# A change to a kernel

A Trainium2 kernel in raw Bass. Each change is traced through the code before it is run; then its result is given, and at the end why.

## The inputs

The reference program's inputs, by name, type and shape:

~~~text
L0_attn_x: float32 [4, 512, 128]
L0_attn_qkv_w: float32 [384, 128]
L0_attn_proj_w: float32 [128, 128]
L0_attn_proj_b: float32 [128]
L0_attn_slopes: float32 [16]
L0_ffn_w1_w: float32 [512, 128]
L0_ffn_w1_s: float32 [512]
L0_ffn_w2_w: float32 [512, 128]
L0_ffn_w2_s: float32 [512]
L0_ffn_h1_w: float32 [512, 512]
L0_ffn_h1_s: float32 [512]
L0_ffn_h2_w: float32 [512, 512]
L0_ffn_h2_s: float32 [512]
L0_ffn_w3_w: float32 [128, 512]
L0_ffn_w3_s: float32 [128]
L1_attn_ln_w: float32 [128]
L1_attn_ln_b: float32 [128]
L1_attn_proj_W: float32 [128, 128]
L1_attn_proj_b: float32 [128]
L1_attn_fconv_W: float32 [128, 128]
L1_attn_fconv_b: float32 [128]
L1_attn_bconv_W: float32 [128, 128]
L1_attn_bconv_b: float32 [128]
L1_attn_deltaBC_W: float32 [96, 128]
L1_attn_dt_W: float32 [128, 64]
L1_attn_dt_b: float32 [128]
L1_attn_A_log: float32 [128, 16]
L1_attn_D: float32 [128]
L1_ffn_w_router: float32 [8, 128]
L1_ffn_w_gate: float32 [256, 128]
L1_ffn_w_down: float32 [8, 128, 256]
L2_attn_Mq: float32 [128, 512]
L2_attn_Mk: float32 [128, 512]
L2_attn_Mv: float32 [128, 128]
L2_ffn_r1_w: float32 [64, 134]
L2_ffn_r1_b: float32 [64]
L2_ffn_r2_w: float32 [32, 64]
L2_ffn_w_up: float32 [32, 512, 128]
L2_ffn_w_down: float32 [32, 128, 256]
L2_ffn_a_up: float32 [16, 256, 128]
L2_ffn_a_down: float32 [16, 128, 128]
L3_attn_w_q: float32 [128, 128]
L3_attn_w_k: float32 [128, 128]
L3_attn_w_v: float32 [128, 128]
L3_attn_w_o: float32 [128, 128]
L3_ffn_gate_weight: float32 [8, 128]
L3_ffn_W1: float32 [8, 128, 512]
L3_ffn_b1: float32 [8, 512]
L3_ffn_W2: float32 [8, 512, 128]
L3_ffn_b2: float32 [8, 128]
L3_ffn_Ws1: float32 [128, 512]
L3_ffn_bs1: float32 [512]
L3_ffn_Ws2: float32 [512, 128]
L3_ffn_bs2: float32 [128]
~~~

## The kernel

This version passes the check below. Parts that the changes do not touch are left out, as marked.

~~~python
import concourse.bass as bass
from concourse import mybir
from contextlib import ExitStack
import numpy as np
F32 = mybir.dt.float32
BF16 = mybir.dt.bfloat16
I32 = mybir.dt.int32
U32 = mybir.dt.uint32
ALU = mybir.AluOpType
ACT = mybir.ActivationFunctionType
AX = mybir.AxisListType
B = 4
N = 512
T = B * N
C = 128
P = 128
TT = T // P
LN_EPS = 1e-5
START = 1
def cols(i, size=N):
    return bass.ds(i * size, size)
def spread(ap, size):
    return ap.unsqueeze(2).to_broadcast([ap.shape[0], ap.shape[1], size])
class Core:
# ... lines 25 to 28 left out
        self.norm_sems = [self.sem(f"norm_{n}") for n in ("centred", "square", "var", "logvar", "rstd")]
    def sb(self, ctx, name, shape, dt=F32):
        return ctx.enter_context(self.nc.sbuf_tensor(name, shape, dt))
    def ps(self, ctx, name, shape, dt=F32):
        return ctx.enter_context(self.nc.psum_tensor(name, shape, dt))
    def sem(self, name, software_dma=False):
        ctx = self.ctx if self.stage_ctx is None else self.stage_ctx
        handle = ctx.enter_context(self.nc.semaphore(name))
        if not software_dma:
            self.unstarted.append(handle)
        self.stage_sems.append(handle)
        return handle
    def flag(self, name):
        return self.sem(name, software_dma=True)
    def block(self):
        if self.unstarted:
            for handle in self.unstarted:
                self.nc.gpsimd.nop().then_inc(handle, START)
            self.unstarted = []
            self.nc.all_engine_barrier()
        return self.nc.Block()
# ... lines 50 to 55 left out
                def _(pool):
                    for handle in self.stage_sems:
                        pool.sem_clear(handle)
        self.stage_ctx = None
def layernorm_stage(core, xT, tag, out=None, prefetch=None, wide_range=False):
    out = xT if out is None else out
    nc = core.nc
    centred_ready, square_ready, var_ready, logvar_ready, rstd_ready = core.norm_sems
# ... lines 64 to 66 left out
        square = core.sb(mem, f"{tag}_sq", [P, T])
        logvar = core.sb(mem, f"{tag}_lv", [P, T])
        rstd = core.sb(mem, f"{tag}_rs", [P, T])
        centred = core.ps(mem, f"{tag}_ps_centred", [P, T])
        var = core.ps(mem, f"{tag}_ps_var", [P, T])
        block = mem.enter_context(core.block())
        @block.sync
        def _(sp):
            if prefetch:
                prefetch(sp)
        @block.tensor
        def _(pe):
            def variance(i):
                pe.wait_ge(square_ready, START + done + i + 1)
                nc.tensor.matmul(var[:, cols(i)], core.avg[:, :], square[:, cols(i)],
                                 start=True, stop=True).then_inc(var_ready, 1)
            for i in range(B):
                nc.tensor.matmul(centred[:, cols(i)], core.centre[:, :], xT[:, cols(i)],
                                 start=True, stop=True).then_inc(centred_ready, 1)
                if i > 0:
                    variance(i - 1)
            variance(B - 1)
# ... lines 89 to 121 left out
        def _(dve):
            for i in range(B):
                dve.wait_ge(rstd_ready, START + done + i + 1)
                nc.vector.tensor_tensor(out[:, cols(i)], centred[:, cols(i)], rstd[:, cols(i)], ALU.mult)
HEADS = 16
HD = C // HEADS
QT = N // P
KT = N // P
# ... lines 130 to 132 left out
STACK = HD * SLICES
GROUP = 4
GROUPS = HEADS // GROUP
ALL_GROUPS = B * GROUPS
HEAD_PAIRS = HEADS // 2
VPAD = 32
VWIDE = 16
LEAST_ROWS = 3
WINDOW = N + (QT - 1) * P
LEAST_AT = 96
PAIRS_OF_TILES = QT - 1
LOWER_ROWS = LEAST_ROWS + 9 * PAIRS_OF_TILES
HALF_AT = 64
# ... lines 146 to 157 left out
def attention_stage(core, A, xT, tag, alibi, first):
    nc = core.nc
    with ExitStack() as mem:
        M = {"wqkv": core.sb(mem, f"{tag}_wqkv", [C, 5, C]),
# ... lines 162 to 183 left out
    def flag(name):
        return core.flag(f"{tag}_{name}")
# ... lines 186 to 193 left out
    loaded = [flag(f"stack{g}_loaded") for g in range(GROUPS)]
# ... lines 195 to 207 left out
    sums_ready = flag("sums")
# ... lines 209 to 287 left out
        block = mem.enter_context(core.block())
# ... lines 289 to 616 left out
            def then(instruction):
                instruction.then_inc(slope_step, 1)
                done[0] += 1
                dve.wait_ge(slope_step, done[0])
# ... lines 621 to 723 left out
                def then(instruction):
                    instruction.then_inc(split_step, 1)
                    done[0] += 1
                    wait(pool, split_step, done[0])
# ... lines 728 to 799 left out
        block = mem.enter_context(core.block())
# ... lines 801 to 811 left out
            def hidden(layer, src, ready):
                for m in range(HT):
                    for k in range(HT):
                        last = nc.tensor.matmul(hid_ps[m][:, :], wh[:, layer, k, m * P:(m + 1) * P], src[:, k, :],
                                                start=(k == 0), stop=(k == HT - 1))
                    last.then_inc(ready, 1)
# ... lines 818 to 885 left out
BRANCHES = 2
STATES = 16
DT_RANK = 64
BC = 2 * STATES
# ... lines 890 to 899 left out
        sb = lambda name, shape, dt=F32: core.sb(mem, f"s_{name}", shape, dt)
# ... lines 901 to 916 left out
        square = sb("sq", [C, N])
# ... lines 918 to 935 left out
        loaded = core.flag("s_loaded")
# ... lines 937 to 942 left out
        square_ready = core.flag("s_square")
# ... lines 944 to 989 left out
        b_ps = core.ps(mem, "s_b_ps", [C, BRANCHES, N])
        c_ps = core.ps(mem, "s_c_ps", [C, BRANCHES, N])
        y_ps = core.ps(mem, "s_y_ps", [C, N])
        prep = core.ps(mem, "s_prep", [P, N])
        block = mem.enter_context(core.block())
# ... lines 995 to 1002 left out
        def _(sp):
            for j in range(B):
                wait(sp, summed, STATES * (j - 1))
                for n in range(BC_PARTS):
                    wait(sp, part_ready, BC_PARTS * j + n + 1)
                    for r in range(BRANCHES):
                        sp.dma_start(bc_parts[n * BC:(n + 1) * BC, j % 2, r, :],
                                     parts[r * BC:(r + 1) * BC, n, :]).then_inc(placed, 16)
# ... lines 1011 to 1272 left out
EXPERTS = 8
# ... lines 1274 to 1282 left out
        iota = core.sb(mem, "m_iota", [P, TT, EXPERTS])
# ... lines 1284 to 1295 left out
def moe_route(core, xT, wr, tri, ones, iota, loaded, combine):
    nc = core.nc
    E = EXPERTS
    logits_ready = core.sem("m_logits")
    shifted_ready = core.sem("m_shifted")
# ... lines 1301 to 1304 left out
    with ExitStack() as mem:
        most = core.sb(mem, "m_most", [P, TT])
# ... lines 1307 to 1312 left out
        second = core.sb(mem, "m_second", [P, TT, E])
# ... lines 1314 to 1316 left out
        logits_ps = core.ps(mem, "m_logits_ps", [P, TT, E])
        prefix_ps = core.ps(mem, "m_prefix_ps", [P, TT, E])
        totals_ps = core.ps(mem, "m_totals_ps", [P, TT, E])
        block = mem.enter_context(core.block())
        @block.tensor
        def _(pe):
            pe.wait_ge(loaded, START + 64)
            for t in range(TT):
                last = nc.tensor.matmul(logits_ps[:, t, :], xT[:, t * P:(t + 1) * P], wr[:, :], start=True, stop=True)
            last.then_inc(logits_ready, 1)
            pe.wait_ge(mask_ready, START + 1)
            nc.tensor.matmul(prefix_ps[:, :, :], tri[:, :], mask[:, :, :], start=True, stop=True)
            nc.tensor.matmul(totals_ps[:, :, :], ones[:, :], mask[:, :, :], start=True,
                             stop=True).then_inc(counts_ready, 1)
        @block.scalar
        def _(act):
            act.wait_ge(shifted_ready, START + 1)
            nc.scalar.activation(gates[:, :, :], shifted[:, :, :], ACT.Exp).then_inc(exp_ready, 1)
# ... lines 1335 to 1337 left out
            def then(instruction):
                instruction.then_inc(step, 1)
                done[0] += 1
                dve.wait_ge(step, START + done[0])
# ... lines 1342 to 1375 left out
def moe_experts(core, xT, wg, wd, loaded, combine):
    nc = core.nc
    E = EXPERTS
# ... lines 1379 to 1385 left out
    turned = core.sem("m_turned")
# ... lines 1387 to 1394 left out
        block = mem.enter_context(core.block())
# ... lines 1396 to 1421 left out
        def _(act):
            with act.Fori(0, B) as i:
                act.wait_ge(y_ready, START + NT * i)
                for m in range(MOE_HT):
                    act.wait_ge(hid_ps_ready, START + MOE_HT * i + m + 1)
                    nc.scalar.activation(hid[:, m, :], hid_ps[m][:, :], ACT.Silu).then_inc(hid_ready, 1)
# ... lines 1428 to 1448 left out
QK = 64
VD = C // QH
HTOK = N // QH
Q_UNITS = QH * HTOK // P
Q_PAIRS = Q_UNITS // 2
Q_SLOTS = QH * Q_PAIRS
Q_GROUPS = B * Q_SLOTS
Q_HEADS = B * QH
# ... lines 1457 to 1459 left out
def query_softmax_stage(core, A, xT):
    nc = core.nc
    loaded = core.flag("q_loaded")
    mean_ready = core.flag("q_mean")
    centred_ready = core.flag("q_centred")
    square_ready = core.flag("q_square")
# ... lines 1466 to 1482 left out
    with ExitStack() as mem:
# ... lines 1484 to 1486 left out
        centred = core.sb(mem, "q_xc", [C, N])
        square = core.sb(mem, "q_sq", [C, N])
# ... lines 1489 to 1494 left out
        most = core.sb(mem, "q_most_sb", [P, Q_GROUPS, 2])
        sums = core.sb(mem, "q_sums", [P, Q_HEADS, Q_UNITS])
# ... lines 1497 to 1501 left out
        block = mem.enter_context(core.block())
# ... lines 1503 to 1512 left out
        def _(sp):
            for dst, name in ((wqk[:, :, :], "wqk"), (wv[:, :, :], "wv"), (mask[:, :], "mask")):
                sp.dma_start(dst, A[f"q_{name}"]).then_inc(loaded, 16)
            for j in range(B):
                for b in range(Q_UNITS):
                    wait(sp, proj_kept, PROJS * j + b + 1)
                    sp.dma_start(q[QK:P, j % 2, Q_HALF + b, :], q[0:QK, j % 2, b, :]).then_inc(q_copied, 16)
                    sp.dma_start(q[0:QK, j % 2, Q_HALF + b, :], q[QK:P, j % 2, b, :]).then_inc(q_copied, 16)
        @block.tensor
        def _(pe):
            def prepare(j, s):
                if s == 0:
                    wait(pe, v_kept, j)
                    nc.tensor.matmul(p_ps[:, :], core.avg[:, :], xT[:, cols(j)], start=True,
                                     stop=True).then_inc(mean_ready, 1)
                if s == 2:
                    wait(pe, square_ready, j + 1)
# ... lines 1530 to 1548 left out
            def scores(g):
# ... lines 1550 to 1557 left out
                for e in range(2):
                    rows = slice(e * QK, (e + 1) * QK)
# ... lines 1560 to 1574 left out
            wait(pe, loaded, 48)
# ... lines 1576 to 1586 left out
        def _(act):
            def prepare(j, s):
                if s == 2:
                    wait(act, var_ready, j + 1)
                    nc.scalar.activation(logvar[:, :], p_ps[:, :], ACT.Ln,
                                         bias=core.eps[:, 0:1]).then_inc(logvar_ready, 1)
                    wait(act, logvar_ready, j + 1)
                    nc.scalar.activation(rstd[:, :], logvar[:, :], ACT.Exp, scale=-0.5).then_inc(rstd_ready, 1)
                if s == 4 + PROJS:
                    wait(act, v_ps_ready, j + 1)
                    nc.scalar.activation(v[:, j % 2, :, :, :],
                                         p_ps[:, :].rearrange("p (h u d) -> p u h d", h=QH, u=Q_UNITS),
                                         ACT.Copy).then_inc(v_kept, 1)
# ... lines 1600 to 1602 left out
            for g in range(Q_GROUPS):
# ... lines 1604 to 1607 left out
                for e in range(2):
                    u = 2 * t + e
                    nc.scalar.activation(probs[:, d % Q_RING, u, :], score_banks(g)[:, e, :], ACT.Exp,
                                         bias=most[:, g, e:e + 1],
                                         accum_out=sums[:, d, u:u + 1]).then_inc(probs_ready, 1)
# ... lines 1613 to 1615 left out
        def _(pool):
            def prepare(j, s):
                if s == 1:
                    wait(pool, centred_ready, j + 1)
                    nc.gpsimd.tensor_tensor(square[:, :], centred[:, :], centred[:, :],
                                            ALU.mult).then_inc(square_ready, 1)
# ... lines 1622 to 1639 left out
        def _(dve):
# ... lines 1641 to 1649 left out
            def prepare(j, s):
                if s == 0:
                    wait(dve, mean_ready, j + 1)
                    nc.vector.tensor_tensor(centred[:, :], xT[:, cols(j)], p_ps[:, :],
                                            ALU.subtract).then_inc(centred_ready, 1)
# ... lines 1655 to 1660 left out
            def invert(d):
                wait(dve, probs_ready, Q_UNITS * (d + 1))
                nc.vector.reciprocal(inverse[:, d, :], sums[:, d, :]).then_inc(inverse_ready, 1)
# ... lines 1664 to 1673 left out
            wait(dve, loaded, 48)
            for g in range(Q_GROUPS):
                i, s = divmod(g, Q_SLOTS)
                d, t = divmod(g, Q_PAIRS)
                wait(dve, scores_ready, g + 1)
                nc.vector.tensor_reduce(most[:, g, :], score_banks(g), axis=AX.X, op=ALU.max,
# ... lines 1680 to 1684 left out
                if i + 1 < B:
                    prepare(i + 1, s)
            invert(Q_HEADS - 1)
            add(Q_HEADS // Q_HALF - 1)
X_EXPERTS = 32
X_CAP = T * 5 // (4 * X_EXPERTS)
X_GROUPS = 16
# ... lines 1692 to 1698 stand in the diff
X_ROW = C + 4
X_CHUNKS = P // X_EXPERTS
X_RING = 8
X_GONE = float(4 * T)
def sparse_stage(core, A, xT):
    nc = core.nc
    rows_dram = nc.dram_tensor("x_rows", (T, X_ROW), F32).ap()
    results_dram = nc.dram_tensor("x_results", (2 * T, C), F32).ap()
    w_loaded = core.flag("x_w_loaded")
    r_loaded = core.flag("x_r_loaded")
    rows_stored = core.flag("x_rows_stored")
    results_zeroed = core.flag("x_results_zeroed")
    with ExitStack() as mem:
        wu = core.sb(mem, "x_wu", [C, X_EXPERTS, 2 * X_INTER])
        wd = core.sb(mem, "x_wd", [P, X_EXPERTS, X_INTER // P, C])
        wau = core.sb(mem, "x_wau", [C, X_GROUPS, 2 * P])
        wad = core.sb(mem, "x_wad", [P, X_GROUPS, C])
        iota = core.sb(mem, "x_iota", [P, TT, X_EXPERTS])
        fetch_at = core.sb(mem, "x_fetch_at", [X_CAP, X_EXPERTS], I32)
# ... lines 1718 to 1733 stand in the diff
                                  (wad[:, :, :], "x_wad")):
                    half = dst.shape[1] // 2
                    for n in range(2):
# ... lines 1737 to 1841 stand in the diff
    shifted_ready = core.flag("x_shifted")
    exp_ready = core.flag("x_exp")
    score_ready = core.flag("x_score")
    score_turned = core.flag("x_score_turned")
    payload_ready = core.flag("x_payload")
    lists_ready = core.flag("x_lists")
    lists_turned = core.flag("x_lists_turned")
    step = core.flag("x_step")
    with ExitStack() as mem:
        zero = core.sb(mem, "x_zero", [P, C])
        most = core.sb(mem, "x_most", [P, TT])
# ... lines 1853 to 1857 left out
        score = core.sb(mem, "x_score_sb", [P, TT, E])
# ... lines 1859 to 1862 left out
        work = core.sb(mem, "x_work", [P, N])
        listed = core.sb(mem, "x_listed", [P, 2, CAP])
        where = core.sb(mem, "x_where", [P, CAP], U32)
        wheref = core.sb(mem, "x_wheref", [P, CAP])
        merged = core.sb(mem, "x_merged", [E, 2, CH * CAP])
        left = core.sb(mem, "x_left", [E, CH * CAP])
# ... lines 1869 to 1878 stand in the diff
            sp.wait_ge(zeroed, 1)
            for k in range(2):
                sp.dma_start(results_dram[k * T:(k + 1) * T, :].rearrange("(p t) c -> p t c", t=TT),
                             zero[:, :].unsqueeze(1).to_broadcast([P, TT, C])).then_inc(results_zeroed, 16)
            sp.wait_ge(payload_ready, 1)
            sp.dma_start(rows_dram.rearrange("(t p) c -> p t c", p=P), xt[:, :, :]).then_inc(rows_stored, 16)
            sp.wait_ge(results_zeroed, 32)
# ... lines 1886 to 1894 stand in the diff
                last = nc.tensor.transpose(turn_ps[:, j * P:(j + 1) * P], quarters[:, j, :], core.ident[:, :])
            last.then_inc(score_turned, 1)
            pe.wait_ge(lists_ready, 1)
# ... lines 1898 to 1907 stand in the diff
            done = [0]
            def then(instruction):
# ... lines 1910 to 1920 stand in the diff
            then(nc.vector.tensor_tensor(probs[:, :, :], probs[:, :, :], spread(total[:, :], E), ALU.mult))
            for t in range(TT):
                last = nc.vector.max(top[:, t, :], probs[:, t, :])
            then(last)
            for t in range(TT):
                last = nc.vector.max_index(index[:, t, :], top[:, t, :], probs[:, t, :])
            then(last)
            then(nc.vector.tensor_copy(indexf[:, :, :], index[:, :, :]))
            for k in range(2):
                last = nc.vector.tensor_tensor(hits[:, k, :, :], iota[:, :, :], spread(indexf[:, :, k], E),
# ... lines 1931 to 1934 left out
            for c in range(CH):
                some = slice(c * TT // CH, (c + 1) * TT // CH)
                last = nc.vector.scalar_tensor_tensor(out=quarters[:, :, c * E:(c + 1) * E], in0=mask[:, some, :],
                                                      scalar=-1.0, in1=probs[:, some, :], op0=ALU.add, op1=ALU.add)
# ... lines 1939 to 1941 left out
            for k in range(2):
                nc.vector.tensor_tensor(xt[:, :, X_WEIGHT + k], top[:, :, k], total[:, :], ALU.mult)
            nc.vector.tensor_copy(xt[:, :, X_FIRST], indexf[:, :, 0])
            dve.wait_ge(place_loaded, 16)
            nc.vector.tensor_copy(xt[:, :, X_PLACE], place[:, :]).then_inc(payload_ready, 1)
            dve.wait_ge(score_turned, 1)
            then(nc.vector.tensor_copy(work[:, :], turn_ps[:, :]))
            for n in range(CAP // 8):
                some = slice(8 * n, 8 * n + 8)
# ... lines 1951 to 1967 left out
            for n in range(CAP // 8):
                some = slice(8 * n, 8 * n + 8)
# ... lines 1970 to 1978 left out
def sparse_experts(core, xT, rows_dram, results_dram, wu, wd, wau, wad, iota, fetch_at, gone,
                   w_loaded, rows_stored, results_zeroed):
    nc = core.nc
    E, G, CAP = X_EXPERTS, X_GROUPS, X_CAP
    JT = X_INTER // P
    PAIR = E // G
    SOME = 2 * PAIR
    CT = TT // B
    fetched = [core.flag(f"x_fetched{n}") for n in range(X_RING)]
    scattered = [core.flag(f"x_scattered{n}") for n in range(X_RING)]
    turned = core.flag("x_slots_turned")
    kept = core.flag("x_slots_kept")
# ... lines 1991 to 2002 left out
    with ExitStack() as mem:
# ... lines 2004 to 2008 left out
        second = core.sb(mem, "x_second", [CAP, E])
# ... lines 2010 to 2017 left out
        block = mem.enter_context(core.block())
# ... lines 2019 to 2025 left out
        def _(sp):
            for n in range(X_RING):
                sp.wait_ge(scattered[n], 16 * E // X_RING)
            parts = results_dram.rearrange("(k p t) c -> p k t c", k=2, p=P)
            for i in range(B):
                sp.dma_start(y[:, :, i * CT:(i + 1) * CT, :], parts[:, :, i * CT:(i + 1) * CT, :]) \
                    .then_inc(results_loaded[i], 16)
        @block.gpsimd
        def _(pool):
            def fetch(e):
                if e >= X_RING:
                    pool.wait_ge(turned, (e - X_RING) // PAIR + 1)
# ... lines 2038 to 2049 left out
            pool.wait_ge(rows_stored, 16)
            pool.wait_ge(results_zeroed, 32)
# ... lines 2052 to 2058 left out
        def _(pe):
            def turn(g):
                if g >= 2:
                    pe.wait_ge(kept, g - 1)
                for n in range(PAIR):
                    e = PAIR * g + n
                    pe.wait_ge(fetched[e % X_RING], 16 * (e // X_RING + 1))
                    last = nc.tensor.transpose(t_ps[g % 2][:, n * CAP:(n + 1) * CAP], got[:, e % X_RING, 0:C],
                                               core.ident[0:CAP, 0:CAP])
                last.then_inc(turned, 1)
            def up(n):
                g, e = UNITS_ALL[n]
                if e is None:
                    pe.wait_ge(kept, g + 1)
                if n >= 3:
                    pe.wait_ge(act_ready, n - 2)
                first, count = (0, PAIR) if e is None else (e % PAIR, 1)
                src = slotsT[:, g % 2, first * CAP:(first + count) * CAP]
# ... lines 2077 to 2133 left out
        def _(dve):
            done = [0]
            def then(instruction):
                instruction.then_inc(place_step, 1)
                done[0] += 1
                dve.wait_ge(place_step, done[0])
# ... lines 2140 to 2144 left out
            def weigh(q):
                mine = slice(q * SOME, (q + 1) * SOME)
                first = q * SOME % X_RING
                for n in range(SOME):
                    dve.wait_ge(fetched[first + n], 16 * (q * SOME // X_RING + 1))
                rows = got[:, first:first + SOME, :]
# ... lines 2151 to 2174 left out
            for i in range(B):
                dve.wait_ge(results_loaded[i], 16)
                mine = y[:, 0, i * CT:(i + 1) * CT, :]
# ... lines 2178 to 2192 left out
def choice_stage(core, A, xT):
    with ExitStack() as mem:
        M = {"gates": core.sb(mem, "c_gates", [GATE_ROWS, T]),
# ... lines 2196 to 2200 left out
             "kept": core.sb(mem, "c_kept", [C, T])}
# ... lines 2202 to 2208 left out
        loaded = core.sem("c_loaded")
        shared_loaded = core.sem("c_shared_loaded")
        w1, w2, b1, bs2, E = M["w1"], M["w2"], M["b1"], M["bs2"], CH_EXPERTS
# ... lines 2212 to 2223 left out
def choice_route(core, xT, M, wr, tri, ones, ones_b, bits, unit, loaded, shared_loaded):
    nc = core.nc
    E = CH_EXPERTS
    gates, gates_b, w1, w2, b1, bs2, kept = (M[n] for n in ("gates", "gates_b", "w1", "w2", "b1", "bs2", "kept"))
    logits_ready = core.sem("c_logits")
    shifted_ready = core.sem("c_shifted")
# ... lines 2230 to 2247 left out
    with ExitStack() as mem:
        most = core.sb(mem, "c_most", [P, TT])
# ... lines 2250 to 2263 left out
        before = core.sb(mem, "c_before", [P, E])
# ... lines 2265 to 2269 left out
        logits_ps = core.ps(mem, "c_logits_ps", [P, TT, E])
# ... lines 2271 to 2275 left out
        turn_ps = [*up_ps, y_ps, last_ps]
        block = mem.enter_context(core.block())
# ... lines 2278 to 2282 left out
        def _(pe):
# ... lines 2284 to 2298 left out
            def chunk(i):
# ... lines 2300 to 2323 left out
        def _(act):
# ... lines 2325 to 2327 left out
            def chunk(i):
                for m in range(CH_HT):
# ... lines 2330 to 2333 left out
                    nc.scalar.activation(hid[:, m, :], up_ps[m % 2][:, :], ACT.Gelu_apprx_tanh,
                                         bias=b1[:, E, m:m + 1]).then_inc(gelu_ready, 1)
# ... lines 2336 to 2346 left out
        def _(pool):
            nc.gpsimd.memset(gate_parts[:, :, :, :], 0.0).then_inc(padded, 1)
            for i in range(B):
                pool.wait_ge(y_copied, START + i + 1)
                nc.gpsimd.tensor_tensor(kept[:, cols(i)], kept[:, cols(i)], xT[:, cols(i)], ALU.add)
        @block.vector
        def _(dve):
            done = [0]
            def then(instruction):
                instruction.then_inc(step, 1)
                done[0] += 1
                dve.wait_ge(step, START + done[0])
# ... lines 2359 to 2418 left out
            nc.vector.tensor_tensor(gate_parts[:, :, 2, 0:E], scores[:, :, :], middle[:, :, :],
                                    ALU.subtract).then_inc(gate_ready, 1)
            for i in range(B):
                dve.wait_ge(gate_turned, START + TT // B * (i + 1))
                nc.vector.tensor_copy(gates[:, cols(i)], turn_ps[i][0:GATE_ROWS, :]).then_inc(gates_copied, 1)
def choice_experts(core, A, xT, M, w_loaded):
    nc = core.nc
    E = CH_EXPERTS
    gates, gates_b, w1, w2, b1, bs2, kept = (M[n] for n in ("gates", "gates_b", "w1", "w2", "b1", "bs2", "kept"))
    RING = 3
    PER = E * CH_HT
    loaded = core.sem("c_b_loaded")
    up_ready = core.sem("c_up")
    gelu_ready = core.sem("c_gelu")
    spread_ready = core.sem("c_spread")
# ... lines 2434 to 2436 left out
    with ExitStack() as mem:
# ... lines 2438 to 2444 left out
        block = mem.enter_context(core.block())
        @block.sync
        def _(sp):
            for dst, name in ((b2[:, :], "c_b2"), (select[:, :, :], "c_select")):
                sp.dma_start(dst, A[name]).then_inc(loaded, 16)
        @block.tensor
        def _(pe):
            pe.wait_ge(loaded, START + 32)
            pe.wait_ge(w_loaded, START + 32)
            with pe.Fori(0, B) as i:
                def up(e):
# ... lines 2456 to 2462 left out
                    nc.tensor.matmul(g_ps[e % 2][:, :], select[:, e, :], gates_b[:, cols(i)],
                                     start=True, stop=True).then_inc(spread_ready, 1)
# ... lines 2465 to 2480 left out
        def _(act):
            with act.Fori(0, B) as i:
                for e in range(E):
                    for m in range(CH_HT):
                        u = e * CH_HT + m
                        if m == 0:
                            act.wait_ge(gated_ready, START + i * E + max(e - 1, 0))
                        act.wait_ge(up_ready, START + i * PER + u + 1)
                        nc.scalar.activation(hid[:, e % 2, m, :], up_ps[u % RING][:, :], ACT.Gelu_apprx_tanh,
                                             bias=b1[:, e, m:m + 1]).then_inc(gelu_ready, 1)
        @block.vector
        def _(dve):
            with dve.Fori(0, B) as i:
                for e in range(E):
                    dve.wait_ge(spread_ready, START + i * E + e + 1)
                    dve.wait_ge(down_ready, START + i * E + max(e - 1, 0))
                    dve.wait_ge(gelu_ready, START + i * PER + (e + 1) * CH_HT)
                    nc.vector.tensor_tensor(gated[:, e % 2, :, :], hid[:, e % 2, :, :],
                                            g_ps[e % 2][:, :].unsqueeze(1).to_broadcast([P, CH_HT, N]),
                                            ALU.mult).then_inc(gated_ready, 1)
                dve.wait_ge(down_ready, START + (i + 1) * E)
                nc.vector.scalar_tensor_tensor(out=xT[:, cols(i)], in0=y_ps[:, :], scalar=bs2[:, 0:1],
                                               in1=kept[:, cols(i)], op0=ALU.add, op1=ALU.add).then_inc(added, 1)
# ... lines 2504 to 2508 left out
    one = np.stack([cos * scale, sin * scale, cos, sin], 1).astype(np.float32)
# ... lines 2510 to 2515 left out
    L = {}
# ... lines 2517 to 2546 left out
    L = {}
# ... lines 2548 to 2552 left out
def lay_ssm(I):
    L = {}
    S = {k[8:]: a for k, a in I.items() if k.startswith("L1_attn_")}
# ... lines 2556 to 2559 left out
    L["s_cst"] = np.stack([S[n] for n in ("ln_w", "ln_b", "proj_b", "fconv_b", "bconv_b", "dt_b", "D")], 1)
    L["s_alog"] = S["A_log"]
    L["s_minus"] = -np.eye(BRANCHES * BC).astype(mybir.dt.np(BF16))
    rows = np.arange(3 * BC)[:, None, None] % BC == np.arange(BC)[None, :, None]
    L["s_select"] = np.broadcast_to(rows, (3 * BC, BC, P)).astype(mybir.dt.np(BF16))
    return L
def lay_moe(I):
    L = {}
    L["m_wr"] = I["L1_ffn_w_router"].T
    L["m_iota"] = np.broadcast_to(np.arange(EXPERTS, dtype=np.float32), (P, TT, EXPERTS))
    L["m_wg"] = I["L1_ffn_w_gate"].T
    L["m_wd"] = I["L1_ffn_w_down"].transpose(2, 0, 1).reshape(MOE_HT, P, EXPERTS * C).transpose(1, 0, 2)
    return L
def lay_query_softmax(I):
    L = {}
    w = np.stack([I["L2_attn_Mq"], I["L2_attn_Mk"]], 1)
    L["q_wqk"] = w.reshape(C, 2, 2, 4, QK).transpose(0, 1, 3, 2, 4).reshape(C, 2, QH * QK)
    L["q_wv"] = I["L2_attn_Mv"].reshape(C, 2, 2, 2, VD).transpose(0, 3, 2, 1, 4).reshape(C, 2, QK)
    odd = np.arange(C) // VD % 2
    L["q_mask"] = np.stack([1 - odd, odd], 1).astype(np.float32)
    return L
def lay_sparse(I):
    L = {}
    S = {k[7:]: a for k, a in I.items() if k.startswith("L2_ffn_")}
    L["x_wu"] = S["w_up"].transpose(2, 0, 1)
    L["x_wd"] = S["w_down"].reshape(X_EXPERTS, C, X_INTER // P, P).transpose(3, 0, 2, 1)
# ... lines 2586 to 2600 stand in the diff
    return L
def lay_attention3(I):
    L = {}
    half = HD // 2
    angles = np.power(np.float32(10000.0), np.float32(2.0) * np.arange(half, dtype=np.float32) / np.float32(HD))
    L |= lay_attention("a3", I["L3_attn_w_q"], I["L3_attn_w_k"], I["L3_attn_w_v"], I["L3_attn_w_o"],
                       [d ^ 1 for d in range(HD)],
                       rope_tables(angles, ([d // 2 for d in range(HD)], [-1, 1] * half)))
    L["a3_bproj"] = np.zeros((C, 1), np.float32)
    return L
def lay_choice(I):
    L = {}
# ... lines 2613 to 2616 left out
    unit = (1 << shift).astype(np.float32)
    unit[0] = 0.0
    L["c_bits"] = np.broadcast_to(bits.astype(np.int32), (P, SEARCH_STEPS, TRIES))
    L["c_unit"] = np.broadcast_to(unit, (P, SEARCH_STEPS))
    L["c_ones_b"] = np.ones((P, P), mybir.dt.np(BF16))
    L["c_w1"] = np.concatenate([I["L3_ffn_W1"], I["L3_ffn_Ws1"][None]], 0).transpose(1, 0, 2)
    L["c_w2"] = np.concatenate([I["L3_ffn_W2"], I["L3_ffn_Ws2"][None]], 0) \
        .reshape(CH_ALL, CH_HT, P, C).transpose(2, 0, 1, 3)
# ... lines 2625 to 2641 left out
    L = {"x": I["L0_attn_x"].reshape(T, C).T,
         "tri": (np.arange(P)[:, None] <= np.arange(P)[None, :]).astype(np.float32),
         "ones": np.ones((P, P), np.float32)}
    for _, lay in STAGES:
        L |= lay(I)
    return L
def network(nc, A, out):
    with ExitStack() as ctx:
        core = Core(nc, ctx)
        xT = core.sb(ctx, "xT", [C, T])
        core.ident = core.sb(ctx, "ident", [P, P])
        core.avg = core.sb(ctx, "avg", [P, P])
        core.eps = core.sb(ctx, "eps", [P, 1])
        core.one = core.sb(ctx, "one", [P, 1])
        core.centre = core.sb(ctx, "centre", [P, P])
        core.ones_row = core.sb(ctx, "ones_row", [P, N])
        core.x_loaded = core.flag("x_loaded")
        core.more_x_loaded = core.flag("more_x_loaded")
        def load_more_x(sp):
            sp.dma_start(xT[:, N:], A["x"][:, N:]).then_inc(core.more_x_loaded, 16)
        core.load_more_x = load_more_x
        zeroed = core.sem("ident_zeroed")
        with core.block() as block:
            @block.sync
            def _(sp):
                sp.dma_start(xT[:, 0:N], A["x"][:, 0:N]).then_inc(core.x_loaded, 16)
            @block.gpsimd
            def _(pool):
# ... lines 2670 to 2673 left out
                nc.gpsimd.memset(core.centre[:, :], -1.0 / C).then_inc(zeroed, 1)
                nc.gpsimd.memset(core.ident[:, :], 0.0).then_inc(zeroed, 1)
# ... lines 2676 to 2680 left out
        for stage, _ in STAGES:
# ... lines 2682 to 2686 left out
            def _(sp):
                sp.dma_start(out, xT[:, :]).then_inc(stored, 16)
                sp.wait_ge(stored, START + 16)
# ... lines 2690 to 2702 left out
~~~

## The check

Each version is built for the chip and then run in the instruction-level simulator with its race detector on. The run must end, and the outputs must be finite and agree with the reference within bounds. A version can fail by a data race, a semaphore race, a deadlock, NaN or inf, wrong values, a read of memory that it has not written, or a refusal by the build. The simulator fills memory that was never written with NaN and refuses most reads of bytes that still belong to an earlier tile. The race detector takes semaphore waits and drains, with what follows from them, as order. Queue order serves between TensorE's matmuls and transposes, except in the row-tile case below; on another engine it does not order a compute instruction's write after an earlier compute instruction's read, whatever the distance. It also counts as data races, when nothing orders them, two engines on one PSUM bank and 32-partition quadrant, reads included; two matmuls from different row tiles of one tiling mode into one bank and quadrant; and two Pool instructions in which different Q7 cores both read or both write the same 16 partitions, the cores being counted from each operand's start partition. A wait on an engine's compute instruction covers its earlier compute instructions. Most reads of SBUF or PSUM bytes last written under another tensor's name are refused, padding included.

## Change 1, to the kernel above

~~~diff
--- before.py
+++ after.py
@@ -1692,7 +1692,9 @@
 X_INTER = 256
 X_ROUTER = C // 2
 PART_ROWS = 32
-STAT_ROWS = 3 * PART_ROWS
+MEANS_AT, LENGTH_AT, SPREAD_AT = 32, 64, 96
+MEANS = 4
+PICKS = 2 * MEANS + PART_ROWS + 1
 ADAPTER_SCALE = 0.05
 TAKEN = -2.0
 X_FIRST, X_WEIGHT, X_PLACE = C, C + 1, C + 3
@@ -1718,16 +1720,15 @@
         gone = core.sb(mem, "x_gone", [X_CAP, X_EXPERTS])
         with ExitStack() as routing:
             r1x = core.sb(routing, "x_r1x", [C, X_ROUTER])
-            r1s = core.sb(routing, "x_r1s", [STAT_ROWS, X_ROUTER])
-            pick = core.sb(routing, "x_pick", [C, 4, 2])
-            r1b = core.sb(routing, "x_r1b", [X_ROUTER, 1])
-            r2 = core.sb(routing, "x_r2", [X_ROUTER, X_EXPERTS])
+            r1s = core.sb(routing, "x_r1s", [P, X_ROUTER])
+            pick = core.sb(routing, "x_pick", [C, PICKS])
+            r1b = core.sb(routing, "x_r1b", [P, 1])
+            r2 = core.sb(routing, "x_r2", [P, X_EXPERTS])
             chunk = core.sb(routing, "x_chunk", [P, 1])
             xt = core.sb(routing, "x_xt", [P, TT, X_ROW])
-            hT = core.sb(routing, "x_hT", [X_ROUTER, T])
             def load_weights(sp):
                 for dst, name in ((r1x[:, :], "x_r1x"), (r1s[:, :], "x_r1s"), (r1b[:, :], "x_r1b"),
-                                  (pick[:, :, :], "x_pick"), (r2[:, :], "x_r2"), (iota[:, :, :], "x_iota"),
+                                  (pick[:, :], "x_pick"), (r2[:, :], "x_r2"), (iota[:, :, :], "x_iota"),
                                   (chunk[:, :], "x_chunk")):
                     sp.dma_start(dst, A[name]).then_inc(r_loaded, 16)
                 for dst, name in ((wu[:, :, :], "x_wu"), (wau[:, :, :], "x_wau"), (wd[:, :, :, :], "x_wd"),
@@ -1737,105 +1738,32 @@
                         sp.dma_start(dst[:, n * half:(n + 1) * half], A[name][:, n * half:(n + 1) * half]) \
                             .then_inc(w_loaded, 16)
             layernorm_stage(core, xT, "x_ln", prefetch=load_weights)
-            sparse_stats(core, xT, r1x, r1s, r1b, pick, r_loaded, xt, hT)
-            sparse_route(core, A, xt, hT, r2, iota, chunk, r_loaded, fetch_at, gone, rows_dram, results_dram,
-                         rows_stored, results_zeroed)
+            sparse_route(core, A, xT, xt, (r1x, r1s, r1b, pick, r2), iota, chunk, r_loaded, fetch_at, gone, rows_dram,
+                         results_dram, rows_stored, results_zeroed)
         sparse_experts(core, xT, rows_dram, results_dram, wu, wd, wau, wad, iota, fetch_at, gone,
                        w_loaded, rows_stored, results_zeroed)
-def sparse_stats(core, xT, r1x, r1s, r1b, pick, loaded, xt, hT):
-    nc = core.nc
-    turned = core.sem("x_turned")
-    kept = core.sem("x_kept")
-    mean_ready = core.sem("x_mean")
-    centred_ready = core.sem("x_centred")
-    squares_ready = core.sem("x_squares")
-    sizes_ready = core.sem("x_sizes_ready")
-    small_ready = core.sem("x_small")
-    sums_ready = core.sem("x_sums_ready")
-    ends_ready = core.sem("x_ends")
-    ends_turned = core.sem("x_ends_turned")
-    cleared = core.sem("x_stats_cleared")
-    stats_kept = core.sem("x_stats_kept")
-    hidden_ready = core.sem("x_hidden")
-    with ExitStack() as mem:
-        statsT = core.sb(mem, "x_statsT", [STAT_ROWS, T])
-        centred = core.sb(mem, "x_xc", [C, T])
-        squares = core.sb(mem, "x_sq", [C, 2, T])
-        sizes = core.sb(mem, "x_sizes", [C, T])
-        small = core.sb(mem, "x_small_sb", [C, T])
-        ends = core.sb(mem, "x_ends_sb", [P, TT, 2])
-        a_ps = core.ps(mem, "x_a_ps", [P, T])
-        b_ps = core.ps(mem, "x_b_ps", [P, T])
-        block = mem.enter_context(core.block())
-        ENDS, ROOTS, MEANS = (slice(n * PART_ROWS, n * PART_ROWS + 2) for n in range(3))
-        @block.tensor
-        def _(pe):
-            for i in range(B):
-                nc.tensor.matmul(b_ps[:, cols(i)], core.avg[:, :], xT[:, cols(i)], start=True,
-                                 stop=True).then_inc(mean_ready, 1)
-            for t in range(TT):
-                nc.tensor.transpose(a_ps[:, t * P:(t + 1) * P], xT[:, t * P:(t + 1) * P],
-                                    core.ident[:, :]).then_inc(turned, 1)
-            pe.wait_ge(loaded, 16 * 7)
-            pe.wait_ge(centred_ready, START + B)
-            for rows, first, second, ready, value in (
-                    (MEANS, (0, xT[:, :]), (1, small[:, :]), small_ready, 1),
-                    (ROOTS, (2, squares[:, 1, :]), (3, squares[:, 0, :]), squares_ready, 2)):
-                pe.wait_ge(ready, START + value)
-                for i in range(B):
-                    for (n, src), start in ((first, True), (second, False)):
-                        last = nc.tensor.matmul(b_ps[rows, cols(i)], pick[:, n, :], src[:, cols(i)],
-                                                start=start, stop=not start)
-                last.then_inc(sums_ready, 1)
-            pe.wait_ge(ends_ready, START + 1)
-            for t in range(TT):
-                last = nc.tensor.transpose(b_ps[ENDS, t * P:(t + 1) * P], ends[:, t, :], core.ident[:, :])
-            last.then_inc(ends_turned, 1)
-            pe.wait_ge(kept, START + B)
-            pe.wait_ge(stats_kept, START + 3)
-            for i in range(B):
-                nc.tensor.matmul(a_ps[0:X_ROUTER, cols(i)], r1x[:, :], xT[:, cols(i)], start=True, stop=False)
-                nc.tensor.matmul(a_ps[0:X_ROUTER, cols(i)], r1s[:, :], statsT[:, cols(i)], start=False,
-                                 stop=True).then_inc(hidden_ready, 1)
-        @block.scalar
-        def _(act):
-            nc.scalar.activation(sizes[:, :], xT[:, :], ACT.Abs).then_inc(sizes_ready, 1)
-            nc.scalar.activation(squares[:, 1, :], xT[:, :], ACT.Square).then_inc(squares_ready, 1)
-            for i in range(B):
-                act.wait_ge(turned, START + (TT // B) * (i + 1))
-                nc.scalar.activation(xt[:, 4 * i:4 * i + 4, 0:C], a_ps[:, cols(i)].rearrange("p (t c) -> p t c", c=C),
-                                     ACT.Copy).then_inc(kept, 1)
-            act.wait_ge(centred_ready, START + B)
-            nc.scalar.activation(squares[:, 0, :], centred[:, :], ACT.Square).then_inc(squares_ready, 1)
-            act.wait_ge(cleared, START + 1)
-            act.wait_ge(sums_ready, START + 1)
-            nc.scalar.activation(statsT[MEANS, :], b_ps[MEANS, :], ACT.Copy).then_inc(stats_kept, 1)
-            act.wait_ge(sums_ready, START + 2)
-            nc.scalar.activation(statsT[ROOTS, :], b_ps[ROOTS, :], ACT.Sqrt).then_inc(stats_kept, 1)
-            act.wait_ge(loaded, 16 * 7)
-            act.wait_ge(hidden_ready, START + B)
-            nc.scalar.activation(hT[:, :], a_ps[0:X_ROUTER, :], ACT.Gelu, bias=r1b[:, 0:1])
-        @block.gpsimd
-        def _(pool):
-            nc.gpsimd.memset(statsT[:, :], 0.0).then_inc(cleared, 1)
-        @block.vector
-        def _(dve):
-            for i in range(B):
-                dve.wait_ge(mean_ready, START + i + 1)
-                nc.vector.tensor_tensor(centred[:, cols(i)], xT[:, cols(i)], b_ps[:, cols(i)],
-                                        ALU.subtract).then_inc(centred_ready, 1)
-            dve.wait_ge(sizes_ready, START + 1)
-            nc.vector.tensor_scalar(small[:, :], sizes[:, :], 1e-6, None, ALU.is_lt).then_inc(small_ready, 1)
-            dve.wait_ge(kept, START + B)
-            nc.vector.tensor_reduce(ends[:, :, 0], xt[:, :, 0:C], axis=AX.X, op=ALU.min)
-            nc.vector.tensor_reduce(ends[:, :, 1], xt[:, :, 0:C], axis=AX.X, op=ALU.max).then_inc(ends_ready, 1)
-            dve.wait_ge(cleared, START + 1)
-            dve.wait_ge(ends_turned, START + 1)
-            nc.vector.tensor_copy(statsT[ENDS, :], b_ps[ENDS, :]).then_inc(stats_kept, 1)
-def sparse_route(core, A, xt, hT, r2, iota, chunk, loaded, fetch_at, gone, rows_dram, results_dram,
+def sparse_route(core, A, xT, xt, weights, iota, chunk, loaded, fetch_at, gone, rows_dram, results_dram,
                  rows_stored, results_zeroed):
     nc = core.nc
     E, CAP, CH = X_EXPERTS, X_CAP, X_CHUNKS
+    CT = TT // B
+    r1x, r1s, r1b, pick, r2 = weights
+    pick_x, pick_small = pick[:, 0:MEANS], pick[:, MEANS:2 * MEANS]
+    pick_length, pick_spread = pick[:, 2 * MEANS:PICKS - 1], pick[:, PICKS - 1:PICKS]
+    centred_ready = core.flag("x_centred")
+    turned = core.flag("x_turned")
+    kept = core.flag("x_kept")
+    small_ready = core.flag("x_small")
+    square_ready = core.flag("x_square")
+    spread_ready = core.flag("x_spread")
+    ends_cleared = core.flag("x_ends_cleared")
+    ends_ready = core.flag("x_ends")
+    sums_ready = core.flag("x_sums_ready")
+    stats_cleared = core.flag("x_stats_cleared")
+    means_kept = core.flag("x_means_kept")
+    roots_kept = core.flag("x_roots_kept")
+    hidden_ready = core.flag("x_hidden")
+    hT_ready = core.flag("x_hT_ready")
     zeroed = core.flag("x_zeroed")
     place_loaded = core.flag("x_place_loaded")
     logits_ready = core.flag("x_logits")
@@ -1869,10 +1797,21 @@
         best = core.sb(mem, "x_best", [E, 8])
         lists = core.sb(mem, "x_lists_sb", [E, CAP])
         fetchf = core.sb(mem, "x_fetchf", [CAP, E])
-        logits_ps = core.ps(mem, "x_logits_ps", [P, TT, E])
-        turn_ps = core.ps(mem, "x_turn_ps", [P, N])
-        lists_ps = core.ps(mem, "x_lists_ps", [P, N])
+        small = core.sb(mem, "x_small_sb", [C, T])
+        square = core.sb(mem, "x_sq", [C, 2, N])
+        spreads = core.sb(mem, "x_spreads", [C, 2, N])
+        statsT = core.sb(mem, "x_statsT", [P, T])
+        ends = core.sb(mem, "x_ends_sb", [P, TT, MEANS])
+        hT = core.sb(mem, "x_hT", [P, 2, N])
+        c_ps = [core.ps(mem, f"x_c_ps{n}", [P, N]) for n in range(2)]
+        a_ps = core.ps(mem, "x_a_ps", [P, N])
+        sums_ps = [core.ps(mem, f"x_sums_ps{n}", [P, N]) for n in range(2)]
+        h_ps = [core.ps(mem, f"x_h_ps{n}", [P, N]) for n in range(2)]
+        logits_ps = [core.ps(mem, "x_logits_ps", [P, N]), a_ps]
+        turn_ps, lists_ps = c_ps
         block = mem.enter_context(core.block())
+        def logits_of(i):
+            return logits_ps[i % 2][:, i // 2 * CT * E:(i // 2 + 1) * CT * E].rearrange("p (t e) -> p t e", e=E)
         @block.sync
         def _(sp):
             sp.dma_start(place[:, :], A["x_place"]).then_inc(place_loaded, 16)
@@ -1886,9 +1825,59 @@
             sp.wait_ge(rows_stored, 16)
         @block.tensor
         def _(pe):
-            pe.wait_ge(loaded, 16 * 7)
+            def centre(i):
+                if i >= 2:
+                    pe.wait_ge(spread_ready, i - 1)
+                nc.tensor.matmul(c_ps[i % 2][:, :], core.centre[:, :], xT[:, cols(i)],
+                                 start=True, stop=True).then_inc(centred_ready, 1)
+            def turn(i):
+                if i >= 1:
+                    pe.wait_ge(kept, i)
+                for t in range(CT):
+                    at = (i * CT + t) * P
+                    last = nc.tensor.transpose(a_ps[:, t * P:(t + 1) * P], xT[:, at:at + P], core.ident[:, :])
+                last.then_inc(turned, 1)
+            def sums(i):
+                out = sums_ps[i % 2]
+                means = slice(MEANS_AT, MEANS_AT + MEANS)
+                if i >= 2:
+                    pe.wait_ge(means_kept, i - 1)
+                    pe.wait_ge(roots_kept, i - 1)
+                pe.wait_ge(square_ready, i + 1)
+                nc.tensor.matmul(out[means, :], pick_x, xT[:, cols(i)], start=True, stop=False)
+                nc.tensor.matmul(out[LENGTH_AT:SPREAD_AT, :], pick_length, square[:, i % 2, :], start=True, stop=True)
+                pe.wait_ge(spread_ready, i + 1)
+                nc.tensor.matmul(out[SPREAD_AT:SPREAD_AT + 1, :], pick_spread, spreads[:, i % 2, :],
+                                 start=True, stop=True)
+                pe.wait_ge(small_ready, 1)
+                nc.tensor.matmul(out[means, :], pick_small, small[:, cols(i)], start=False, stop=False)
+                pe.wait_ge(ends_ready, i + 1)
+                for t in range(CT):
+                    last = nc.tensor.matmul(out[means, t * P:(t + 1) * P], ends[:, i * CT + t, :], core.ident[:, :],
+                                            start=False, stop=(t == CT - 1))
+                last.then_inc(sums_ready, 1)
+            def hidden(i):
+                out = h_ps[i // 2][i % 2 * X_ROUTER:(i % 2 + 1) * X_ROUTER, :]
+                nc.tensor.matmul(out, r1x[:, :], xT[:, cols(i)], start=True, stop=False)
+                pe.wait_ge(means_kept, i + 1)
+                pe.wait_ge(roots_kept, i + 1)
+                nc.tensor.matmul(out, r1s[:, :], statsT[:, cols(i)], start=False, stop=True).then_inc(hidden_ready, 1)
+            for k in range(B + 2):
+                if k < B:
+                    centre(k)
+                    turn(k)
+                if k == 0:
+                    pe.wait_ge(loaded, 16 * 7)
+                if 1 <= k <= B:
+                    sums(k - 1)
+                if k >= 2:
+                    hidden(k - 2)
             for t in range(TT):
-                last = nc.tensor.matmul(logits_ps[:, t, :], hT[:, t * P:(t + 1) * P], r2[:, :], start=True, stop=True)
+                i, j = divmod(t, CT)
+                rows = slice(i % 2 * X_ROUTER, (i % 2 + 1) * X_ROUTER)
+                pe.wait_ge(hT_ready, i // 2 + 1)
+                last = nc.tensor.matmul(logits_of(i)[:, j, :], hT[rows, i // 2, j * P:(j + 1) * P], r2[rows, :],
+                                        start=True, stop=True)
             last.then_inc(logits_ready, 1)
             pe.wait_ge(score_ready, 1)
             for j in range(TT // CH):
@@ -1898,10 +1887,33 @@
             nc.tensor.transpose(lists_ps[0:CAP, 0:E], lists[:, :], core.ident[0:E, 0:E]).then_inc(lists_turned, 1)
         @block.scalar
         def _(act):
+            def roots(i):
+                rows = slice(LENGTH_AT, SPREAD_AT + 1)
+                act.wait_ge(stats_cleared, 1)
+                act.wait_ge(sums_ready, i + 1)
+                nc.scalar.activation(statsT[rows, cols(i)], sums_ps[i % 2][rows, :], ACT.Sqrt).then_inc(roots_kept, 1)
+            for i in range(B):
+                if i >= 2:
+                    act.wait_ge(sums_ready, i - 1)
+                nc.scalar.activation(square[:, i % 2, :], xT[:, cols(i)], ACT.Square).then_inc(square_ready, 1)
+                act.wait_ge(centred_ready, i + 1)
+                nc.scalar.activation(spreads[:, i % 2, :], c_ps[i % 2][:, :], ACT.Square).then_inc(spread_ready, 1)
+                act.wait_ge(turned, i + 1)
+                nc.scalar.activation(xt[:, i * CT:(i + 1) * CT, 0:C], a_ps[:, :].rearrange("p (t c) -> p t c", c=C),
+                                     ACT.Copy).then_inc(kept, 1)
+                if i > 0:
+                    roots(i - 1)
+            roots(B - 1)
+            act.wait_ge(loaded, 16 * 7)
+            for n in range(2):
+                act.wait_ge(hidden_ready, 2 * n + 2)
+                nc.scalar.activation(hT[:, n, :], h_ps[n][:, :], ACT.Gelu, bias=r1b[:, 0:1]).then_inc(hT_ready, 1)
             act.wait_ge(shifted_ready, 1)
             nc.scalar.activation(probs[:, :, :], score[:, :, :], ACT.Exp).then_inc(exp_ready, 1)
         @block.gpsimd
         def _(pool):
+            nc.gpsimd.memset(ends[:, :, 0:2], 0.0).then_inc(ends_cleared, 1)
+            nc.gpsimd.memset(statsT[:, :], 0.0).then_inc(stats_cleared, 1)
             nc.gpsimd.memset(zero[:, :], 0.0).then_inc(zeroed, 1)
         @block.vector
         def _(dve):
@@ -1910,11 +1922,33 @@
                 instruction.then_inc(step, 1)
                 done[0] += 1
                 dve.wait_ge(step, done[0])
+            def means(i):
+                rows = slice(MEANS_AT, MEANS_AT + MEANS)
+                dve.wait_ge(sums_ready, i + 1)
+                nc.vector.tensor_copy(statsT[rows, cols(i)], sums_ps[i % 2][rows, :]).then_inc(means_kept, 1)
+            then(nc.vector.tensor_scalar(small[:, :], xT[:, :], -1e-6, None, ALU.is_gt))
+            nc.vector.scalar_tensor_tensor(out=small[:, :], in0=xT[:, :], scalar=1e-6, in1=small[:, :],
+                                           op0=ALU.is_lt, op1=ALU.mult).then_inc(small_ready, 1)
+            dve.wait_ge(ends_cleared, 1)
+            dve.wait_ge(stats_cleared, 1)
+            for i in range(B):
+                mine = xt[:, i * CT:(i + 1) * CT, 0:C]
+                dve.wait_ge(kept, i + 1)
+                nc.vector.tensor_reduce(ends[:, i * CT:(i + 1) * CT, 2], mine, axis=AX.X, op=ALU.min)
+                nc.vector.tensor_reduce(ends[:, i * CT:(i + 1) * CT, 3], mine, axis=AX.X,
+                                        op=ALU.max).then_inc(ends_ready, 1)
+                if i > 0:
+                    means(i - 1)
+            means(B - 1)
             dve.wait_ge(loaded, 16 * 7)
             dve.wait_ge(logits_ready, 1)
-            then(nc.vector.tensor_reduce(most[:, :], logits_ps[:, :, :], axis=AX.X, op=ALU.max))
-            nc.vector.tensor_tensor(score[:, :, :], logits_ps[:, :, :], spread(most[:, :], E),
-                                    ALU.subtract).then_inc(shifted_ready, 1)
+            for i in range(B):
+                last = nc.vector.tensor_reduce(most[:, i * CT:(i + 1) * CT], logits_of(i), axis=AX.X, op=ALU.max)
+            then(last)
+            for i in range(B):
+                some = slice(i * CT, (i + 1) * CT)
+                last = nc.vector.tensor_tensor(score[:, some, :], logits_of(i), spread(most[:, some], E), ALU.subtract)
+            last.then_inc(shifted_ready, 1)
             dve.wait_ge(exp_ready, 1)
             then(nc.vector.tensor_reduce(total[:, :], probs[:, :, :], axis=AX.X, op=ALU.add))
             then(nc.vector.reciprocal(total[:, :], total[:, :]))
@@ -2586,15 +2620,16 @@
     L["x_wau"] = S["a_up"].transpose(2, 0, 1)
     L["x_wad"] = S["a_down"].transpose(2, 0, 1)
     L["x_r1x"] = S["r1_w"][:, :C].T
-    L["x_r1s"] = np.zeros((STAT_ROWS, X_ROUTER), np.float32)
-    for n, stat in enumerate((2, 3, 1, 4, 0, 5)):
-        L["x_r1s"][n // 2 * PART_ROWS + n % 2] = S["r1_w"][:, C + stat]
-    pick = np.zeros((4, 2), np.float32)
-    pick[0, 0] = pick[1, 1] = 1.0 / C
-    pick[2, 1], pick[3, 0] = 1.0, 1.0 / (C - 1)
-    L["x_pick"] = np.broadcast_to(pick, (C, 4, 2))
-    L["x_r1b"] = S["r1_b"].reshape(X_ROUTER, 1)
-    L["x_r2"] = S["r2_w"].T
+    L["x_r1s"] = np.zeros((P, X_ROUTER), np.float32)
+    for row, stat in ((MEANS_AT, 0), (MEANS_AT + 1, 5), (MEANS_AT + 2, 2), (MEANS_AT + 3, 3), (LENGTH_AT, 4),
+                      (SPREAD_AT, 1)):
+        L["x_r1s"][row] = S["r1_w"][:, C + stat]
+    pick = np.zeros(PICKS, np.float32)
+    pick[0] = pick[MEANS + 1] = 1.0 / C
+    pick[2 * MEANS], pick[PICKS - 1] = 1.0, 1.0 / (C - 1)
+    L["x_pick"] = np.broadcast_to(pick, (C, PICKS))
+    L["x_r1b"] = np.tile(S["r1_b"], 2).reshape(P, 1)
+    L["x_r2"] = np.tile(S["r2_w"].T, (2, 1))
     L["x_iota"] = np.broadcast_to(np.arange(X_EXPERTS, dtype=np.float32), (P, TT, X_EXPERTS))
     L["x_chunk"] = (np.arange(P) // X_EXPERTS * N + 1).astype(np.float32).reshape(P, 1)
     L["x_place"] = (np.arange(P)[:, None] * TT + np.arange(TT)[None, :]).astype(np.float32)
~~~

### Trace

1. Hunks in order.
   - Constants: `STAT_ROWS` goes; `MEANS_AT, LENGTH_AT, SPREAD_AT` = 32, 64, 96, `MEANS` = 4, `PICKS` = 41 come.
   - Weight tiles: `r1s`, `r1b`, `r2` grow to 128 rows, `pick` becomes [C, 41], the routing-wide `hT` goes.
   - `sparse_stats` is removed with its 13 semaphores and block. `sparse_route` gains 14 flags.
   - Allocations: new SBUF tiles; PSUM becomes `c_ps` x2, `a_ps`, `sums_ps` x2, `h_ps` x2 and one logits bank. `turn_ps, lists_ps` alias `c_ps`; `logits_ps[1]` is `a_ps`.
   - PE, ACT, Pool and DVE streams get the statistics pipeline; the logits split over two banks.
   - Host layout of `x_r1s`, `x_pick`, `x_r1b`, `x_r2`.

2. Space. Each PSUM tile is [128, 512] fp32, one 2 KiB bank; 2+1+2+2+1 = 8, exactly full. `layernorm_stage` takes 4+4 banks, so nothing else holds PSUM there. In SBUF, small 8 KiB, square 4, spreads 4, statsT 8, hT 4 and ends 0.25 make 28.25 KiB, against 48 KiB in the old stats scope plus 8 KiB of old `hT`. The full route total cannot be formed because some allocations are left out. The printed persistent tiles are near 143 KiB and the visible route tiles near 20 KiB, well below 208 KiB.

3. Does removing the stats block lose an order? The new flags start at 0 and every wait counts from 0; no `START` remains in the printed route code. The block boundary after layernorm stays: layernorm's last DVE writes of `out` carry no increment, just as old `hT` carried none into route. Within route, `xt[..., 0:C]` is now written by ACT in the same block as the SP store. DVE waits `kept` up to 4 before the instructions leading to `payload_ready`, and SP waits that. Ordered.

4. Host values. `pick[0]` and `pick[5]` are 1/C: `pick_x` column 0 gives the mean in row 32, `pick_small` column 1 gives the small fraction in row 33. `ends` columns 2, 3 give min and max in rows 34, 35, columns 0, 1 being zero. `pick[8]` = 1 puts the sum of squares in row 64, rows 65-95 becoming zero; `pick[40]` = 1/127 puts the variance in row 96. The new weights map 0, 5, 2, 3, 4, 1 to these rows. The old map gave stat 0 and 5 to means, 2 and 3 to ends, 1 to spread, 4 to length. They agree. `abs(x) < 1e-6` becomes `(x > -1e-6) * (x < 1e-6)`, the same, with `then` between the two steps.

5. Could one `start=True` in a sums bank wipe another group? The outputs are rows 32:36, 64:96 and 96:97, hence quadrants 1, 2, 3. The Trainium skill's PSUM page limits the clear to the written quadrants of the bank. Quadrant 1 gets `pick_x` with start over 512 columns, then only start=False writes: `small`, then four `ends` pieces of 128 columns. Each adds. Stop on the last piece only has no effect on data by that page.

6. PE buffer reuse.
   - `centre(2)` waits `spread_ready` 1, ACT's read of `c_ps[0]`; `centre(3)` waits 2.
   - `turn(1)` waits `kept` 1; `turn(3)` waits 3.
   - `sums(2)` waits `means_kept` 1 and `roots_kept` 1, the readers of `sums_ps[0]`; `sums(3)` waits 2.
   - ACT rewrites `square[:, 0]` and `spreads[:, 0]` at i=2 after `sums_ready` 1, which follows PE's reads and, through `square_ready` and `spread_ready`, ACT's own earlier writes.
   - DVE reads quadrant 1 while ACT reads quadrants 2 and 3 of one bank: different quadrants.

7. Does the pipeline cycle? PE k=0: centre 0, turn 0, `loaded` 112 (seven DMAs). k=1: centre 1, turn 1 on `kept` 1, sums 0 on square 1, spread 1, small, ends 1; DVE gives ends 1 from `kept` 1. ACT i=1 gives `kept` 2 before `roots(0)`, so turn 2 at k=2 is free. sums 1 needs square 2, spread 2, ends 2, all issued before `roots(0)` or `means(0)`. hidden 0 needs `means_kept` and `roots_kept` 1, from sums 0. k=3: centre 3 on spread 2, turn 3 on `kept` 3; ACT i=2 needs `sums_ready` 1, centred 3, turned 3, all already issued. sums 2, hidden 1 on roots 2 from sums 1. k=4: sums 3, hidden 2; k=5: hidden 3 on means and roots 4, given by the closing `means(3)` and `roots(3)`. No cycle.

8. `statsT` rows never computed are zero from Pool. ACT waits `stats_cleared` before every root, DVE before the loop. PE's full-height read follows both kept counts, so it has the zeros too. `ends` zeros reach PE through `ends_cleared` and `ends_ready`. Pool's three memsets write different tiles.

9. hidden(i): i=0, 1 go to `h_ps[0]` rows 0:64, 64:128; i=2, 3 to `h_ps[1]`. The start=True of i=1 clears quadrants 2-3 only. ACT reads `h_ps[0]` after `hidden_ready` 2 and `h_ps[1]` after 4; all 128 rows are written, and the bias is tiled twice.

10. Logits have K=64 at partitions 0 or 64, so two row tiles. Do they meet in one bank? i=0, 2 (rows 0:64) use `logits_ps[0]` columns 0:128, 128:256; i=1, 3 (rows 64:128) use `a_ps`, same columns. Each bank sees one row tile, so the collision the PSUM page describes for row tiles is absent. `a_ps` was last read by ACT for `kept` 4, earlier in ACT's stream than the `hT_ready` PE waits on. DVE reads after `logits_ready`, on the last matmul. `lhsT` and `rhs` share `rows`.

11. Aliases: `turn_ps` = `c_ps[0]` is written after `score_ready`, itself after hT and thus after ACT's spread reads; `lists_ps` = `c_ps[1]` later still. Operands: `roots` covers 33 rows from 64, inside the array; output starts 32, 64, 96 are the legal column positions in the Trainium skill's TensorE page. The DVE subtract has one PSUM input and writes `score`, read by ACT after `shifted_ready`.

12. Values: centring through `core.centre` differs from subtraction only by rounding, a small risk for close router choices. No fault is found. The riskiest new access is the logits write into reused `a_ps` from the second row tile, closed by `pe.wait_ge(hT_ready, i // 2 + 1)` and the `i % 2` bank choice. The forecast is a pass.

Verdict before the run: it passes the check (chance of passing: 84 in 100).

### Result

The version passed the check. It also gave the right result on a Trainium2 chip.

## Why change 1 passed

A near version failed with a data race:

~~~text
PsumBankConflict: PSUM bank conflict (core 0): PE WRITE(x_logits_ps) and the earlier PE WRITE(x_logits_ps) both use PSUM bank 7, partitions 0-31, and nothing orders them: the earlier instruction is PE instruction #3227 and engine PE is only synchronized with PE instructions through #3219. PSUM collision: two Tensor Engine matmuls from different row tiles (stationary operands at SBUF partitions 0 and 64, tiling mode 64x128) write the same PSUM bank quadrant (partitions 0-127 and 0-127) without ordering. The PE array runs different row tiles of one tiling mode concurrently; on trn2 this is NRT error 1004 (PSUM_COLLISION) at 4 or more fp32 columns per matmul and silently wrong sums at 1-2 colum [cut]
~~~

From that version to this one:

~~~diff
--- before.py
+++ after.py
@@ -1808,7 +1808,9 @@
         sums_ps = [core.ps(mem, f"x_sums_ps{n}", [P, N]) for n in range(2)]
         h_ps = [core.ps(mem, f"x_h_ps{n}", [P, N]) for n in range(2)]
-        logits_ps = core.ps(mem, "x_logits_ps", [P, TT, E])
+        logits_ps = [core.ps(mem, "x_logits_ps", [P, N]), a_ps]
         turn_ps, lists_ps = c_ps
         block = mem.enter_context(core.block())
+        def logits_of(i):
+            return logits_ps[i % 2][:, i // 2 * CT * E:(i // 2 + 1) * CT * E].rearrange("p (t e) -> p t e", e=E)
         @block.sync
         def _(sp):
@@ -1875,5 +1877,5 @@
                 rows = slice(i % 2 * X_ROUTER, (i % 2 + 1) * X_ROUTER)
                 pe.wait_ge(hT_ready, i // 2 + 1)
-                last = nc.tensor.matmul(logits_ps[:, t, :], hT[rows, i // 2, j * P:(j + 1) * P], r2[rows, :],
+                last = nc.tensor.matmul(logits_of(i)[:, j, :], hT[rows, i // 2, j * P:(j + 1) * P], r2[rows, :],
                                         start=True, stop=True)
             last.then_inc(logits_ready, 1)
@@ -1941,7 +1943,11 @@
             dve.wait_ge(loaded, 16 * 7)
             dve.wait_ge(logits_ready, 1)
-            then(nc.vector.tensor_reduce(most[:, :], logits_ps[:, :, :], axis=AX.X, op=ALU.max))
-            nc.vector.tensor_tensor(score[:, :, :], logits_ps[:, :, :], spread(most[:, :], E),
-                                    ALU.subtract).then_inc(shifted_ready, 1)
+            for i in range(B):
+                last = nc.vector.tensor_reduce(most[:, i * CT:(i + 1) * CT], logits_of(i), axis=AX.X, op=ALU.max)
+            then(last)
+            for i in range(B):
+                some = slice(i * CT, (i + 1) * CT)
+                last = nc.vector.tensor_tensor(score[:, some, :], logits_of(i), spread(most[:, some], E), ALU.subtract)
+            last.then_inc(shifted_ready, 1)
             dve.wait_ge(exp_ready, 1)
             then(nc.vector.tensor_reduce(total[:, :], probs[:, :, :], axis=AX.X, op=ALU.add))
~~~

The riskiest place is the logits loop. `hT[rows, i // 2, ...]` and `r2[rows, :]` start at partition 0 for i = 0 and 2, and at partition 64 for i = 1 and 3, so these K = 64 matmuls use two row tiles. All of them write 128 output partitions, hence all four quadrants. `pe.wait_ge(hT_ready, i // 2 + 1)` asks for the same value for i = 0 and 1, so nothing orders t = 4 after t = 0 to 3.

The near version sent all 16 products to one `logits_ps[:, t, :]` bank. Its message names this: two PE writes of `x_logits_ps` in bank 7, stationary operands at partitions 0 and 64, mode 64x128. The message and the Trainium skill's PSUM page agree on the rule: different row tiles of one tiling mode may not write one bank and quadrant at once. Queue order is no protection there.

Here `logits_ps[i % 2]` follows the same parity as `rows`, so each bank meets one row tile: its own bank for i = 0 and 2, `a_ps` for i = 1 and 3. Columns 0:128 and 128:256 hold each bank's two chunks. Reusing `a_ps` is safe because ACT's last read of it, the one for `kept` 4, precedes the `hT_ready` increments that PE waits on. DVE's reads were changed to `logits_of(i)` to match.

The trace in hindsight. The forecast was right. Step 10 decided it: it asked whether the two row tiles meet in one bank, and closed that by the `i % 2` bank choice; the wait on `hT_ready` covers the reuse of `a_ps` after ACT's read, not the two row tiles.

Step 2 is false in "the visible route tiles near 20 KiB": the older printed route tiles sum to about 10 KiB, and with the 28.25 KiB of new ones to about 38 KiB. With roughly 143 KiB of longer-lived tiles the printed sum is about 181 KiB, still below 208 KiB; some allocations are left out. The successful build settles the space doubt. The pass settles step 12's rounding doubt for the tested inputs only.

To carry over. When matmuls of one tiling mode are split into chunks whose operands start at partitions 0 and 64, check that chunks from different row tiles write different PSUM banks or quadrants, or are separated by a wait that covers the earlier chunk's matmuls or an explicit drain; PE queue order alone does not cover them.
